# A change to a kernel

A Trainium2 kernel in raw Bass. Each change is traced through the code before it is run; then its result is given, and at the end why.

## The inputs

The reference program's inputs, by name, type and shape:

~~~text
x: float32 [2, 512, 128]
cond_256: float32 [2, 32]
L0_cond_rms_w: float32 [128]
L0_cond_wg_W: float32 [128, 8]
L0_cond_wg_b: float32 [8]
L0_cond_gg_W: float32 [32, 8]
L0_cond_gg_b: float32 [8]
L0_cond_W1: float32 [8, 128, 256]
L0_cond_b1: float32 [8, 256]
L0_cond_W2: float32 [8, 256, 256]
L0_cond_b2: float32 [8, 256]
L0_cond_W3: float32 [8, 256, 128]
L0_cond_b3: float32 [8, 128]
L0_ffn_q_w: float32 [128, 128]
L0_ffn_q_b: float32 [128]
L0_ffn_k_w: float32 [128, 64]
L0_ffn_k_b: float32 [64]
L0_ffn_v_w: float32 [128, 64]
L0_ffn_v_b: float32 [64]
L0_ffn_o_w: float32 [128, 128]
L0_ffn_o_b: float32 [128]
L0_ffn_router_w: float32 [128, 8]
L0_ffn_router_b: float32 [8]
L0_ffn_w1: float32 [8, 128, 256]
L0_ffn_b1: float32 [8, 256]
L0_ffn_w2: float32 [8, 256, 128]
L0_ffn_b2: float32 [8, 128]
L1_cond_Wqkv: float32 [384, 128]
L1_cond_bqkv: float32 [384]
L1_cond_Wout: float32 [128, 128]
L1_cond_bout: float32 [128]
L1_cond_Wc1: float32 [128, 160]
L1_cond_bc1: float32 [128]
L1_cond_Wc2: float32 [16, 128]
L1_cond_bc2: float32 [16]
L1_cond_We1: float32 [128, 32]
L1_cond_be1: float32 [128]
L1_cond_We2: float32 [128, 128]
L1_cond_be2: float32 [128]
L1_cond_ln_g: float32 [128]
L1_cond_ln_b: float32 [128]
L1_ffn_router_w: float32 [16, 128]
L1_ffn_router_b: float32 [16]
L1_ffn_w1: float32 [16, 128, 512]
L1_ffn_b1: float32 [16, 512]
L1_ffn_w2: float32 [16, 512, 128]
L1_ffn_b2: float32 [16, 128]
~~~

## The kernel

This version passes the check below. Parts that the changes do not touch are left out, as marked.

~~~python
import concourse.bass as bass
from concourse import mybir
from contextlib import ExitStack
P = 128
B, S, D = 2, 512, 128
TPB = S // P
NT = B * TPB
EA, MA = 8, 256
EB, MB = 8, 256
EC, MC = 16, 512
CAP = 160
WA = 4 * MA + 4
GA = ((1, 4), (4, 8))
NTA = tuple(2 * (b - a) + EA - 1 for a, b in GA)
S0 = EA + 3
S1 = S0 + NTA[0]
NIA = S1 + NTA[1]
# ... lines 18 to 23 left out
HPG = 4
NG = H // HPG
SL = 32
# ... lines 27 to 30 left out
FI = 0.3 * 0.7
# ... lines 32 to 41 left out
def places(fields):
    at, out = 0, {}
# ... lines 44 to 49 left out
def build(nc, x_tok_d, xT_d, early_d, late_d, sel_d, wa_d, wb_d, wc_d, out_d):
# ... lines 51 to 53 left out
    with ctx:
# ... lines 55 to 114 left out
        NV = B * TPB * H * VW
        v_c = sb("v_c", [P, NV + S])
        vaug = v_c[:, 0:NV].rearrange("p (b t h v) -> p b t h v", b=B, t=TPB, h=H)
        cT = v_c[:, NV:NV + S]
        Kp = sb("Kp", [P, 3, HPG, S], F32R)
# ... lines 120 to 127 left out
        Qs = sb("Qs", [P, 3, S], F32R)
        Qm = sb("Qm", [P, 2, S], F32R)
# ... lines 130 to 145 left out
        fz = sb("fz", [B, D])
        fst = sb("fst", [B, 6])
        fag = sb("fag", [B, 2])
        fsd = sb("fsd", [B, 4])
        fpT = sb("fpT", [P, B])
        fe = sb("fe", [B, S])
# ... lines 152 to 178 left out
        taken = {s: sem("taken_" + s) for s in SLOTS}
        def ps(s):
            a, b = SLOTS[s]
            return PS[:, a, :] if b == a + 1 else PS[:, a:b, :]
# ... lines 183 to 194 left out
        xp_in = [[sem(f"xp_in{g}_{q}") for q in range(TPB)] for g in range(2)]
# ... lines 196 to 200 left out
        field_rT, field_var, field_sd, field_fp = sem("field_rT"), sem("field_var"), sem("field_sd"), sem("field_fp")
        field_mx, field_exp = sem("field_mx"), sem("field_exp")
        H_done, Kp_set, MP_ready, pv_read = sem("high_parts"), sem("Kp_set"), sem("maxima_placed"), sem("exps_used")
# ... lines 204 to 213 left out
        def la(name):
            a, b = LATE_AT[name]
            return late[:, a:b]
        ident = ea("ident")
        filled_at = {}
        def wait_full(eng, key):
            s, n = filled_at[key]
            eng.wait_ge(full[s], n)
            return ps(s)
        def wait_taken(eng, key):
            s, n = filled_at[key]
            eng.wait_ge(taken[s], n)
# ... lines 226 to 228 left out
        def maxima_at(i, place):
            n = 3 if i in (TPB - 1, TPB) else 2
            first = 2 * (i + TPB + 1) + (0 if i < TPB else 1 if i == TPB else 2)
            return [divmod(h, 2) for h in (range(first, first + 1) if place == 0 else range(first + 1, first + n))]
        KEYS = NGB - 3
        def jobs(L, i, place):
            G, kt = divmod(i, TPB)
            more = G + 2 < NGB
            if place == 0:
# ... lines 238 to 244 stand in the diff
                    NG * TPB + 9: [("y", 0)] * L,
                    **({STEPS - 6: [("logits", 0)], STEPS - 4: [("count", 0)]} if L else
                       {STEPS - 4: [("logits", 0)], STEPS - 2: [("weightsT", 0)], STEPS - 1: [("bias", 0)]})}.get(i, [])
            return out + [("stackK", G + 3)] * (kt == TPB - 1 and G + 3 < NGB)
        halves = [("max", m, half) for m in range(TPB) for half in range(2)]
        early_jobs = {1: {(8, 0): [("cT", 0)], (8, 1): [("qk", 0, 0)], (9, 0): [("qk", 0, 1)],
                       (9, 1): [("stackK", 0), ("stackK2", 0)], (10, 1): [("stackQ", 0)], (11, 0): [("v", 0)],
                       (11, 1): [("stackK", 1), ("stackK2", 1)], (12, 1): [("stackQ", 1)], (13, 0): [("tanh", 0)],
                       (13, 1): [("stackK", 2), ("stackK2", 2)], (14, 1): [("place", 0), ("coh", 0)],
                       (15, 0): [("maxT", 0), ("max", TPB, 0)], (15, 1): [("max", TPB, 1)]}}
        for k, half in enumerate(halves):
            at = (11 + k // 2, k % 2)
            early_jobs[1][at] = [half] + early_jobs[1].get(at, [])
        a_jobs = {(1, 0): [("count_a", 0)], (3, 2): [("count_a", 1)], (5, 2): [("gates_a",)],
                  (S0 - 2, 1): [("xp", 0, 0)], (S0 + 1, 1): [("xp", 0, 1)], (S0 + 5, 1): [("xp", 0, 2)],
# ... lines 260 to 279 stand in the diff
            return (0, n - S0) if n < S1 else (1, n - S1)
        def xp_at(g, i):
            return 4 * ((TPB * g + i // 4) % 2) + i % 4
        def weights_of(n):
            return wa[:, n, :] if n < EA else wa_ring[:, (n - S0) % RING, :]
        late_jobs = {0: [("turn", NGB - 1)], 1: [("aoT", B - 1)], 2: [("proj", B - 1)], 3: [("logits", B - 1)],
                     5: [("weightsT", B - 1)], 6: [("bias", B - 1)]}
# ... lines 287 to 303 left out
        def _(pe):
            fills = {s: 0 for s in SLOTS}
            mm = nc.tensor.matmul
            def claim(key, s):
                if fills[s]:
                    pe.wait_ge(taken[s], fills[s])
                fills[s] += 1
                filled_at[key] = (s, fills[s])
                return ps(s)
            def filled(last, key):
                last.then_inc(full[filled_at[key][0]], 1)
# ... lines 315 to 324 left out
            def field(step):
# ... lines 326 to 334 left out
                elif step == 2:
                    pe.wait_ge(field_fp, 1)
# ... lines 337 to 342 left out
            def attention(L):
                hd = HD[L]
                src = c0 if L == 0 else x1
                def cT_(b):
# ... lines 347 to 350 left out
                    transposes((L, "cT", b), "mi", [src[:, b * TPB + t, :] for t in range(TPB)])
                def qk(b, i):
                    wait_taken(pe, (L, "cT", b))
                    w = la("wqk0") if L == 0 else la(("wq1", "wk1")[i])
                    filled(mm(claim((L, "qk", b, i), "mi"), w, cT, start=True, stop=True), (L, "qk", b, i))
                def v(b):
                    wait_taken(pe, (L, "cT", b))
                    p = claim((L, "v", b), "mi")
                    for t in range(TPB):
                        last = mm(p[:, t * P:t * P + H * hd], cT[:, t * P:(t + 1) * P], la("wv0" if L == 0 else "wv1"),
                                  start=True, stop=True)
                    filled(last, (L, "v", b))
                def tanh(b):
                    filled(mm(claim(("tanh", b), "mi"), la("wc1x"), cT, start=True, stop=True), ("tanh", b))
                def coh_(b):
                    wait_taken(pe, ("tanh", b))
                    p = claim(("coh", b), "mi")
                    for t in range(TPB):
                        last = mm(p[:, t * H:(t + 1) * H], tT[:, t * P:(t + 1) * P], la("wc2"), start=True, stop=True)
                    filled(last, ("coh", b))
                def vsum_(b):
                    wait_taken(pe, (L, "v", b))
                    p = claim(("vsum", b), "mi")
                    for t in range(TPB):
                        last = mm(p[:, 0:P], la("ones"), vaug[:, b, t, :, 0:hd], start=(t == 0), stop=(t == TPB - 1))
                    filled(last, ("vsum", b))
                def stack(G, i):
                    b, g = divmod(G, NG)
                    if G == 0:
                        pe.wait_ge(sel_in, 16 * (L + 1))
                    wait_taken(pe, (L, "qk", b, L))
# ... lines 382 to 388 stand in the diff
                    G, qt = divmod(m, TPB)
                    if G >= NGB:
# ... lines 391 to 396 stand in the diff
                        p = claim((L, "max", G, qt, j), slots[j % 2])
                        filled(mm(p, Qs[:, G % 3, qt * P:(qt + 1) * P], Kp[:, G % 3, j, :], start=True, stop=True),
                               (L, "max", G, qt, j))
                def place_maxima(G):
                    pe.wait_ge(MP_ready, L * NGB + G + 1)
                    p = claim((L, "mT", G), "mi")
                    for qt in range(TPB):
                        last = mm(p[:, qt * P:(qt + 1) * P], MP[:, qt, :, :].rearrange("p j s -> p (j s)"), ident_r[:, :],
                                  start=True, stop=True)
                    filled(last, (L, "mT", G))
                def scores(i, jp):
                    G, kt = divmod(i, TPB)
                    if kt == 0 and jp == 0:
# ... lines 410 to 417 stand in the diff
                    b, g = divmod(G, NG)
                    if kt == 0:
                        claim((L, "pv", G), "pv")
                        wait_taken(pe, (L, "v", b))
                    p = ps("pv")
                    for jp in range(2):
                        wait_taken(pe, (L, "s", i, jp))
                    for j in range(HPG):
                        r = 2 * (i % 2) + j // 2
                        last = mm(p[SL * j:SL * j + VW, :], vaug[:, b, kt, g * HPG + j, :], E4[:, r, j % 2, :],
                                  start=(kt == 0), stop=(kt == TPB - 1), tile_position=(0, SL * j))
                    if kt < TPB - 1:
                        last.then_inc(pv_read, 1)
                    else:
                        filled(last, (L, "pv", G))
                def turn(G):
                    wait_taken(pe, (L, "pv", G))
                    transposes((L, "o", G), "mi", [OT[:, q * P:(q + 1) * P] for q in range(TPB)])
                def aoT_(b):
# ... lines 437 to 442 stand in the diff
                        last = mm(p[:, q * P:(q + 1) * P], ao[:, q, :], ident,
                                  start=(L == 0), stop=(L == 0 or q == TPB - 1))
                    filled(last, key)
                def proj(b):
                    wait_taken(pe, (L, "aoT", b))
                    if L == 0:
                        filled(mm(claim(("mla", b), "mi"), la("wo0"), aoT, start=True, stop=True), ("mla", b))
                    else:
                        filled(mm(claim(("yT", b), "mi"), la("wout"), aoT, start=True, stop=True), ("yT", b))
                def y_(b):
                    p = claim(("y", b), "m0" if b else "mi")
                    for t in range(TPB):
                        last = mm(p[:, t * P:(t + 1) * P], aoT[:, t * P:(t + 1) * P], la("wout"), start=True, stop=True)
                    filled(last, ("y", b))
                def logits(b):
                    wait_taken(pe, ("mla" if L == 0 else "yT", b))
                    p = claim((L, "logits", b), "mi")
                    n, src, w = (EB, mlaT, "rb_w") if L == 0 else (EC, yT, "rc_w")
                    for t in range(TPB):
                        T = b * TPB + t
                        last = mm(p[:, t * n:(t + 1) * n], src[:, T * P:(T + 1) * P], la(w), start=True, stop=True)
# ... lines 464 to 466 left out
                def count(b):
                    pe.wait_ge(ohb_ready, b + 1)
                    pe.wait_ge(consts_b, 2)
                    p = claim(("count", b), "mi")
                    for t in range(TPB):
                        T = b * TPB + t
                        for u in range(T + 1):
                            last = mm(p[:, t * EC:(t + 1) * EC], before_b[:, :] if u == T else ones_b[:, :],
                                      ohb[:, u, :], start=(u == 0), stop=(u == T))
                    filled(last, ("count", b))
                def job(name, *at):
# ... lines 478 to 481 left out
                    elif name == "max":
                        maxima(*at)
                    elif name not in ("stackK2", "place", "sum_a"):
                        {"y": y_, "logits": logits, "count": count, "weightsT": lambda b: weightsT("b", b),
                         "bias": lambda b: bias("b", b, la("b2b")), "cT": cT_, "qk": qk, "v": v, "tanh": tanh,
                         "coh": coh_, "vsum": vsum_, "turn": turn,
                         "maxT": place_maxima, "aoT": aoT_, "proj": proj}[name](*at)
# ... lines 489 to 507 left out
                        aoT_(B - 1)
                        keep_warm(3)
                        proj(B - 1)
                        keep_warm(3)
                return {"job": job, "main": main, "values": values}
            pe.wait_ge(early_in, 16)
            p = claim("gb", "mi")
            for b in range(B):
# ... lines 516 to 521 stand in the diff
                    mm(p, wH[:, cols], mH, start=(i == 0), stop=False)
                    mm(p, wL[:, cols], mH, start=False, stop=False)
                    last = mm(p, wH[:, cols], mL, start=False, stop=(i == len(terms) - 1))
                return last
            def a_h1(n):
                g, i = item_a(n)
                if g is None:
                    pe.wait_ge(wa_in[n], 16)
                    x = xT[:, 0:P]
                else:
                    pe.wait_ge(ring_set, n - S0 + 1)
                    wait_taken(pe, ("xp", g, i // 4))
                    x = xpT[:, xp_at(g, i), :]
                p, w = claim(("a1", n), ("p2", "p3")[n % 2]), weights_of(n)
                for c in range(2):
                    last = mm(p[:, c * P:(c + 1) * P], w[:, c * P:(c + 1) * P], x, start=True, stop=True)
                filled(last, ("a1", n))
            def a_h2(n):
                wait_taken(pe, ("a1", n))
                p, w = claim(("a2", n), ("p4", "p5")[n % 2]), weights_of(n)
                for c in range(2):
                    for k in range(2):
                        o = MA + k * MA + c * P
                        last = mm(p[:, c * P:(c + 1) * P], w[:, o:o + P], h1_a[:, n % 3, k, :], start=(k == 0), stop=(k == 1))
                filled(last, ("a2", n))
            def a_out(n):
                wait_taken(pe, ("a2", n))
                p, w = claim(("a3", n), "m0"), weights_of(n)
                for k in range(2):
                    o = 3 * MA + k * P
                    last = mm(p[:, 0:P], h2_a[:, n % 3, k, :], w[:, o:o + P], start=(k == 0), stop=(k == 1))
                filled(last, ("a3", n))
            def count_a(g):
                pe.wait_ge(consts_b, 2)
                pe.wait_ge(oha_ready, g + 1)
                p = claim(("acount", g), "mi")[:, 0:(TPB + 1) * EA].rearrange("p (t e) -> p t e", e=EA)
                mm(p, before_b[:, :], oha[:, g, :, :], start=True, stop=False)
                for u in range(1, TPB + 1):
                    last = mm(p[:, u:, :], ones_b[:, :], oha[:, g, 0:TPB + 1 - u, :], start=False, stop=(u == TPB))
                filled(last, ("acount", g))
            def xp(g, q):
                pe.wait_ge(xp_in[g][q], 16)
                transposes(("xp", g, q), "mi", [xp_tok(g, q)[:, t, :] for t in range(min(4 * q + 4, NTA[g]) - 4 * q)])
# ... lines 565 to 567 left out
            def bias(kind, b, rows):
                wait_taken(pe, (kind, "cwT", b))
                p = claim((kind, "bias", b), "pv" if kind == "a" else "mi")
                for t in range(TPB):
                    last = mm(p[:, t * P:(t + 1) * P], cwT[:, t * P:(t + 1) * P], rows[0:EA, :], start=True, stop=True)
                filled(last, (kind, "bias", b))
            def first_of(L, n, place, free):
                for name, *at in early_jobs[L].get((n, place), []):
                    if name == "max":
                        at.append(("m1" if free % 2 else "m0", "pv"))
                    second["job"](name, *at)
            pe.wait_ge(gate_w_ready, 1)
            p = claim("gl", "m0")
            for t in range(NT):
                last = mm(p[:, t * EA:(t + 1) * EA], xT[:, t * P:(t + 1) * P], wgs[:, :], start=True, stop=True)
            filled(last, "gl")
# ... lines 584 to 590 stand in the diff
                    first["job"](name, *at, *([("m1", "pv")] if name == "max" else []))
            a_h1(0)
            a_h1(1)
            for n in range(NIA + 2):
                for k in a_jobs.get((n, 0), []):
                    a_job(*k)
                if live(n):
                    a_h2(n)
                if live(n - 2):
                    a_out(n - 2)
                for k in a_jobs.get((n, 1), []):
                    a_job(*k)
                if live(n + 2):
                    a_h1(n + 2)
                for k in a_jobs.get((n, 2), []):
# ... lines 606 to 609 left out
            def b_h1(n):
                b, e = divmod(n, EB)
                pe.wait_ge(mla_split, b + 1)
                p = claim(("b1", n), f"s{n % 2}")
                m = slice(b * S, (b + 1) * S)
                for c in range(2):
                    last = split(p[:, c, :], [(wb_high[e], wb_low[e], slice(c * P, (c + 1) * P),
                                               mla_high[:, m], mla_low[:, m])])
                filled(last, ("b1", n))
            def b_out(n):
# ... lines 620 to 622 left out
                p = claim(("b2", n), "m1" if n % 2 else "m0")
# ... lines 624 to 647 left out
                transposes((kind, q), ("pv", "mi")[n % 2], [src[tiles * q + i] for i in range(tiles)])
            def c_h1(e):
# ... lines 650 to 652 left out
                p = claim(("c1", e), f"s{e % 2}")
                for c in range(FC):
                    last = mm(p[:, c // 2, (c % 2) * CAP:(c % 2 + 1) * CAP], wc[e][:, c * P:(c + 1) * P],
                              pkT[:, e * CAP:(e + 1) * CAP], start=True, stop=True)
                filled(last, ("c1", e))
            def c_out(e):
                wait_taken(pe, ("c1", e))
                p = claim(("c2", e), "m1" if e % 2 else "m0")
                for c in range(FC):
                    o = MC + c * P
                    last = mm(p[:, 0:CAP], wc[e][:, o:o + P], hC[:, e % 2, c, :], start=(c == 0), stop=(c == FC - 1))
                filled(last, ("c2", e))
            turns = 0
            for kind, k in c_steps:
                if kind == "h1":
                    c_h1(k)
                elif kind == "out":
# ... lines 670 to 678 left out
                        src = [eoT[:, t * P:(t + 1) * P] for t in range(NST)]
                    turned(kind, k, src, turns)
                    turns += 1
        @block.scalar
        def _(act):
            A = nc.scalar.activation
            def field(step):
                if step == 0:
# ... lines 687 to 699 stand in the diff
            last.then_inc(ssq_done, 1)
            act.wait_ge(var_done, 1)
            A(rstd[:, :], ssq[:, :], ACT.Sqrt).then_inc(sd_done, 1)
            def a_h1(n):
                p, w = wait_full(act, ("a1", n)), weights_of(n)
                if live(n - 3):
                    wait_full(act, ("a2", n - 3))
                for c in range(2):
                    last = A(h1_a[:, n % 3, c, :], p[:, c * P:(c + 1) * P], ACT.Relu, bias=w[:, 4 * MA + c:4 * MA + c + 1])
                last.then_inc(taken[filled_at["a1", n][0]], 1)
            def a_h2(n):
                p, w = wait_full(act, ("a2", n)), weights_of(n)
                if live(n - 3):
                    wait_full(act, ("a3", n - 3))
                for c in range(2):
                    o = 4 * MA + 2 + c
                    last = A(h2_a[:, n % 3, c, :], p[:, c * P:(c + 1) * P], ACT.Relu, bias=w[:, o:o + 1])
                last.then_inc(taken[filled_at["a2", n][0]], 1)
            def a_out(n):
                p = wait_full(act, ("a3", n))[:, 0:P]
                if n < EA:
                    A(y_dense[:, n, :], p, ACT.Copy).then_inc(taken["m0"], 1)
                else:
                    s = n - S0
                    if s >= YRING:
                        act.wait_ge(y_out[s % YRING], 16 * (s // YRING))
                    A(y_a[:, s % YRING, :], p, ACT.Copy).then_inc(taken["m0"], 1)
            def gates_a():
                act.wait_ge(shifted, 1)
                A(pr[:, :, 0:EA], lg[:, :, 0:EA], ACT.Exp).then_inc(expd, 1)
            def xp(g, q):
                p = wait_full(act, ("xp", g, q))
                n, a = min(4 * q + 4, NTA[g]) - 4 * q, xp_at(g, 4 * q)
                A(xpT[:, a:a + n, :].rearrange("p i s -> p (i s)"), p[:, 0:n * P], ACT.Copy).then_inc(taken["mi"], 1)
            def attention(L):
                def cT_(b):
                    p = wait_full(act, (L, "cT", b))
                    A(cT, p, ACT.Copy).then_inc(taken["mi"], 1)
                def qk(b, i):
                    p = wait_full(act, (L, "qk", b, i))
                    hi = kH if i else qH
                    A(hi[:, :], p, ACT.Identity, bias=la("bqk0" if L == 0 else ("bq1", "bk1")[i])).then_inc(H_done, 1)
                def tanh(b):
                    p = wait_full(act, ("tanh", b))
                    A(tT, p, ACT.Tanh, bias=bc1c[:, b:b + 1]).then_inc(taken["mi"], 1)
                def coh_(b):
                    wait_taken(act, ("coh", b))
                    A(coh[:, :, :], coh2[:, b, :, :], ACT.Exp, scale=-1.0).then_inc(coh_e, 1)
                def stackK(G, half):
                    if G >= 3:
                        if half == 0:
                            p = wait_full(act, (L, "stack", G, 0))
                            if L * KEYS + G > 4:
                                act.wait_ge(Kp_set, HPG * (L * KEYS + max(G - 4, 0)))
                            A(Ks[:, G % 2, :], p, ACT.Identity, bias=la("minus")).then_inc(taken["mi"], 1)
                        return
                    p = wait_full(act, (L, "stack", G, 0))
                    for j in (2 * half, 2 * half + 1):
                        r = slice(SL * j, SL * (j + 1))
                        last = A(Kp[r, G % 3, j, :], p[r, :], ACT.Identity, bias=la("minus")[r, :])
                    if half:
# ... lines 761 to 767 stand in the diff
                        Gu, ku = divmod(i - 2, TPB)
                        act.wait_ge(pv_read, (L * NGB + Gu) * (TPB - 1) + ku + 1)
                    p = wait_full(act, (L, "s", i, jp))
                    A(E4[:, 2 * (i % 2) + jp, :, :], p, ACT.Exp, scale=float(HD[L]) ** -0.5).then_inc(taken[f"s{jp}"], 1)
                def take_values(G):
                    p = wait_full(act, (L, "pv", G))
                    A(OT, p, ACT.Copy).then_inc(taken["pv"], 1)
                def aoT_(b):
                    p = wait_full(act, (L, "aoT", b))
                    A(aoT, p, ACT.Copy).then_inc(taken[filled_at[(L, "aoT", b)][0]], 1)
                def proj(b):
                    if L == 0:
                        p = wait_full(act, ("mla", b))
                        A(mlaT[:, b * S:(b + 1) * S], p, ACT.Identity, bias=la("bo0")).then_inc(taken["mi"], 1)
                    else:
                        p = wait_full(act, ("yT", b))
                        A(yT[:, b * S:(b + 1) * S], p, ACT.Identity, bias=la("bout_col")).then_inc(taken["mi"], 1)
                def logits(b):
                    if L == 0:
                        act.wait_ge(shifted, 1 + b + 1)
                        T = slice(b * TPB, (b + 1) * TPB)
                        A(pr[:, T, 0:EB], lg[:, T, 0:EB], ACT.Exp).then_inc(expd, 1)
                def count(b):
                    act.wait_ge(gdiff, b + 1)
                    T = slice(b * TPB, (b + 1) * TPB)
                    A(gate[:, 1, T], gden[:, T], ACT.Exp).then_inc(gexp, 1)
                def job(name, *at):
                    if name in ("stackK", "stackK2"):
                        stackK(at[0], int(name == "stackK2"))
                    elif name in ("cT", "qk", "tanh", "coh", "stackQ", "aoT", "proj", "logits", "count"):
                        {"logits": logits, "count": count, "cT": cT_, "qk": qk, "tanh": tanh, "coh": coh_,
                         "stackQ": stackQ, "aoT": aoT_, "proj": proj}[name](*at)
# ... lines 800 to 808 left out
                            job(*k)
                    if L == 1:
                        take_values(NGB - 1)
                        aoT_(B - 1)
                        proj(B - 1)
                return {"job": job, "main": main, "take_values": take_values}
            first = attention(0)
# ... lines 816 to 823 stand in the diff
            a_h1(1)
# ... lines 825 to 831 stand in the diff
                for k in a_jobs.get((n, 1), []):
                    a_job(*k)
                if live(n + 2):
                    if n + 2 < EA:
                        act.wait_ge(wa_in[n + 2], 16)
                    a_h1(n + 2)
                for k in a_jobs.get((n, 2), []):
                    a_job(*k)
            first["main"]()
            def b_h1(n):
# ... lines 842 to 846 left out
                for c in range(2):
                    o = LATE_AT["b1b"][0] + 2 * e + c
                    last = A(hb[:, c, :], p[:, c, :], ACT.Gelu, bias=late[:, o:o + 1])
# ... lines 850 to 866 left out
            def c_h1(e):
# ... lines 868 to 870 left out
                for c in range(FC):
                    o = LATE_AT["b1c"][0] + FC * e + c
                    last = A(hC[:, e % 2, c, :], p[:, c // 2, (c % 2) * CAP:(c % 2 + 1) * CAP], ACT.Gelu,
                             bias=late[:, o:o + 1])
                last.then_inc(taken[f"s{e % 2}"], 1)
            for kind, k in c_steps:
                if kind == "h1":
                    c_h1(k)
                elif kind != "out" and k % 2:
# ... lines 880 to 885 left out
                    A(to, p, ACT.Copy).then_inc(taken[filled_at[(kind, k)][0]], 1)
        @block.vector
        def _(dve):
            V = nc.vector
            links = [0]
            def link(ins):
                links[0] += 1
                ins.then_inc(dve_chain, 1)
                dve.wait_ge(dve_chain, links[0])
# ... lines 895 to 909 left out
            def softmax8(nth, tiles):
                T = slice(tiles[0], tiles[-1] + 1)
                link(V.reduce_max(rmx[:, T], lg[:, T, 0:8], AX.X))
                V.tensor_tensor(lg[:, T, 0:8], lg[:, T, 0:8], wide(rmx[:, T], 8), ALU.subtract).then_inc(shifted, 1)
# ... lines 914 to 918 left out
            V.tensor_copy(ident_r[:, :], ident).then_inc(consts_r, 1)
            V.tensor_copy(before_b[:, :], ea("before")).then_inc(consts_b, 1)
            V.memset(ones_b[:, :], 1.0).then_inc(consts_b, 1)
            V.tensor_scalar(wgs[:, :], ea("wg"), ea("rms"), None, ALU.mult).then_inc(gate_w_ready, 1)
            dve.wait_ge(ssq_done, 1)
            V.tensor_scalar(ssq[:, :], ssq[:, :], 1.0 / D, 1e-6, ALU.mult, ALU.add).then_inc(var_done, 1)
            p = wait_full(dve, "gb")
            pv = p[:, 0:B * EA].rearrange("p (b e) -> p b e", b=B)
            V.tensor_tensor(gbias[:, :, :], pv, ea("gg_b").unsqueeze(1).to_broadcast([P, B, EA]),
                            ALU.add).then_inc(taken["mi"], 1)
# ... lines 929 to 935 left out
            pv = p[:, 0:NT * EA].rearrange("p (t e) -> p t e", e=EA)
            V.tensor_tensor(lg[:, :, 0:EA], pv, wide(rstd[:, :], EA), ALU.mult).then_inc(taken["m0"], 1)
# ... lines 938 to 942 left out
            def experts_a(g):
# ... lines 944 to 946 left out
                V.tensor_tensor(oha[:, g, a - g * TPB:TPB, :], oh[:, 0, a:T[-1] + 1, 0:EA], oh[:, 1, a:T[-1] + 1, 0:EA],
                                ALU.add).then_inc(oha_ready, 1)
            def places_a(g):
# ... lines 950 to 957 left out
                V.tensor_tensor(rank[:, :, :], p[:, 0:TPB, :], first_at[:, :].unsqueeze(1).to_broadcast([P, TPB, EA]),
                                ALU.add).then_inc(taken["mi"], 1)
# ... lines 960 to 976 left out
            def ring(s, e):
                if s >= RING:
                    wait_full(dve, ("a3", S0 + s - RING))
                V.tensor_copy(wa_ring[:, s % RING, :], wa[:, bass.ds(e, 1), :].rearrange("p a n -> p (a n)")
                              ).then_inc(ring_set, 1)
            def gates_a():
# ... lines 983 to 990 left out
                V.tensor_tensor(cw[:, :, :], cw[:, :, :], lg[:, :, 0:EA], ALU.add).then_inc(cw_ready, B)
            def dense_a(e):
                wait_taken(dve, ("a3", e))
                link(V.scalar_tensor_tensor(c0[:, 0, :], y_dense[:, e, :], cw[:, 0, e:e + 1], c0[:, 0, :], ALU.mult, ALU.add))
            def sum_a(g):
# ... lines 996 to 1008 left out
            V.tensor_tensor(lg[:, :, 0:EA], top8[:, :, :], wide(rmx[:, :], EA), ALU.subtract).then_inc(shifted, 1)
# ... lines 1010 to 1019 left out
            def a_h2(n):
# ... lines 1021 to 1023 left out
                for c in range(2):
                    o = 4 * MA + 2 + c
                    last = V.tensor_scalar(h2_a[:, n % 3, c, :], p[:, c * P:(c + 1) * P], w[:, o:o + 1], 0.0, ALU.add, ALU.max)
                last.then_inc(taken[filled_at["a2", n][0]], 1)
            acc_at = {}
            def combine(kind, n, acc):
                b, e = divmod(n, 8)
                key = ("b2", n)
                p = wait_full(dve, key)
                if e:
                    dve.wait_ge(*acc_at[kind, n - 1])
                for t in range(TPB):
                    T = b * TPB + t
                    last = V.scalar_tensor_tensor(acc[:, T, :], p[:, t * P:(t + 1) * P], cw[:, T, e:e + 1], acc[:, T, :],
                                                  ALU.mult, ALU.add)
                last.then_inc(taken[filled_at[key][0]], 1)
                s, k = filled_at[key]
# ... lines 1041 to 1043 left out
                V.tensor_copy(cwT[:, :], p[0:EA, :]).then_inc(taken["mi"], 1)
            def bias(kind, b, acc):
                p = wait_full(dve, (kind, "bias", b))
                a = acc[:, b * TPB:(b + 1) * TPB, :].rearrange("p t d -> p (t d)")
                if kind == "a":
                    V.tensor_copy(a, p).then_inc(taken[filled_at[(kind, "bias", b)][0]], 1)
                else:
                    dve.wait_ge(x_cond_set, 1)
                    V.tensor_tensor(a, a, p, ALU.add).then_inc(taken[filled_at[(kind, "bias", b)][0]], 1)
                wait_taken(dve, (kind, "bias", b))
            def field(step):
                if step == 1:
                    p = wait_full(dve, "field1")
                    V.tensor_tensor(fz[:, :], p[0:B, 0:P], la("be2")[0:B, :], ALU.add).then_inc(taken["mi"], 1)
                    wait_taken(dve, "field1")
                    link(V.bn_stats(fst[:, :], fz[:, :]))
# ... lines 1060 to 1078 stand in the diff
                    p = wait_full(dve, (L, "qk", b, i))
                    dve.wait_ge(H_done, (b + 1) if L == 0 else B + 2 * b + i + 1)
                    hi, lo = (kH, kL) if i else (qH, qL)
                    bias = la("bqk0" if L == 0 else ("bq1", "bk1")[i])
                    V.scalar_tensor_tensor(lo[:, :], p, bias, hi[:, :], ALU.add, ALU.subtract).then_inc(taken["mi"], 1)
                def v(b):
                    p = wait_full(dve, (L, "v", b))
                    if L == 0 and b == 0:
                        dve.wait_ge(clear0, 1)
                    pvv = p.rearrange("p (t c) -> p t c", t=TPB)[:, :, 0:H * hd]
                    for t in range(TPB):
                        last = V.tensor_tensor(vaug[:, b, t, :, 0:hd], pvv[:, t, :].rearrange("p (h d) -> p h d", d=hd),
                                               la("bv0" if L == 0 else "bv1").rearrange("p (h d) -> p h d", d=hd), ALU.add)
                    last.then_inc(taken["mi"], 1)
                def coh_(b):
                    p = wait_full(dve, ("coh", b))
                    V.tensor_tensor(coh2[:, b, :, :], p[:, 0:TPB * H].rearrange("p (t h) -> p t h", h=H),
                                    la("bc2").unsqueeze(1).to_broadcast([P, TPB, H]), ALU.add).then_inc(taken["mi"], 1)
                def vsum_(b):
                    p = wait_full(dve, ("vsum", b))
                    V.tensor_scalar(vsum[:, b, :], p[0:B, 0:P], ident[0:B, b:b + 1], None,
                                    ALU.mult).then_inc(taken["mi"], 1)
                    dve.wait_ge(coh_e, b + 1)
                    link(V.tensor_scalar(coh[:, :, :], coh[:, :, :], 1e-8 / (1.0 - FI), (1.0 + 1e-8) / (1.0 - FI),
                                         ALU.mult, ALU.add))
                    link(V.reciprocal(coh2[:, b, :, :], coh[:, :, :]))
                def maxima(m, half):
                    G, qt = divmod(m, TPB)
                    if G >= NGB:
                        return
                    for j in (2 * half, 2 * half + 1):
                        key = (L, "max", G, qt, j)
                        p = wait_full(dve, key)
                        V.reduce_max(mx[:, G % 2, qt, j:j + 1], p, AX.X).then_inc(taken[filled_at[key][0]], 1)
                def place(G):
# ... lines 1114 to 1118 left out
                    V.tensor_tensor(MP[:, :, :, 1], mx[:, G % 2, :, :], MP[:, :, :, 0], ALU.subtract).then_inc(MP_ready, 1)
                def put_maxima(G):
                    p = wait_full(dve, (L, "mT", G))
                    V.tensor_tensor(Qm[:, G % 2, :], p, Qs[:, G % 3, :], ALU.add).then_inc(taken["mi"], 1)
# ... lines 1123 to 1136 left out
                def y_(b):
                    p = wait_full(dve, ("y", b))
                    V.tensor_tensor(y[:, b * TPB:(b + 1) * TPB, :], p.rearrange("p (t d) -> p t d", t=TPB),
                                    la("bout").unsqueeze(1).to_broadcast([P, TPB, D]), ALU.add).then_inc(
                        taken[filled_at[("y", b)][0]], 1)
                def logits(b):
# ... lines 1143 to 1146 left out
                    V.tensor_tensor(lg[:, T, 0:n], p[:, 0:TPB * n].rearrange("p (t e) -> p t e", e=n),
                                    la(rb).unsqueeze(1).to_broadcast([P, TPB, n]), ALU.add).then_inc(taken["mi"], 1)
                    wait_taken(dve, (L, "logits", b))
                    if L == 0:
# ... lines 1151 to 1157 left out
                        V.tensor_tensor(cw[:, T, :], cw[:, T, :], wide(rsm[:, T], EB), ALU.mult).then_inc(cw_ready, 1)
                    else:
                        top2(EC, lg, tiles)
                        V.tensor_tensor(ohb[:, T, :], oh[:, 0, T, :], oh[:, 1, T, :], ALU.add).then_inc(ohb_ready, 1)
                        V.tensor_tensor(gden[:, T], top8[:, T, 1], top8[:, T, 0], ALU.subtract).then_inc(gdiff, 1)
                        if b:
                            y_(b)
                def count(b):
# ... lines 1166 to 1168 left out
                    V.tensor_tensor(pr[:, T, :], oh[:, 1, T, :], p, ALU.mult).then_inc(taken["mi"], 1)
# ... lines 1170 to 1184 left out
                    link(V.tensor_tensor(gate[:, :, T], gate[:, :, T], kept[:, :, T], ALU.mult))
                    link(V.tensor_tensor(gden[:, T], gate[:, 0, T], gate[:, 1, T], ALU.add))
                    link(V.tensor_scalar(gden[:, T], gden[:, T], 1e-9, None, ALU.add))
                    link(V.reciprocal(gden[:, T], gden[:, T]))
                    for k in range(2):
                        last = V.tensor_tensor(gate[:, k, T], gate[:, k, T], gden[:, T], ALU.mult)
                    link(last)
                def job(name, *at):
                    if name == "max":
                        maxima(*at)
                    elif name == "place":
                        place(*at)
                    elif name in ("logits", "count", "weightsT", "bias", "qk", "v", "coh", "vsum", "turn", "maxT", "y", "sum_a"):
                        {"y": y_, "logits": logits, "count": count, "weightsT": lambda b: weightsT("b", b),
                         "bias": lambda b: bias("b", b, x1), "qk": qk, "v": v, "coh": coh_, "vsum": vsum_,
                         "sum_a": sum_a, "turn": norm, "maxT": put_maxima}[name](*at)
                def main():
                    for i in range(STEPS):
                        G, kt = divmod(i, TPB)
                        if kt == (TPB - 2 if G else TPB - 1) and G + 1 < NGB:
                            place(G + 1)
# ... lines 1206 to 1209 left out
                        for m in maxima_at(i, 1):
                            maxima(*m)
                        for k in jobs(L, i, 1):
                            job(*k)
                    if L == 1:
                        norm(NGB - 1)
                return {"job": job, "main": main}
            first = attention(0)
# ... lines 1218 to 1225 stand in the diff
                for k in a_jobs.get((n, 0), []):
                    a_job(*k)
# ... lines 1228 to 1234 stand in the diff
                for k in a_jobs.get((n, 1), []) + a_jobs.get((n, 2), []):
                    a_job(*k)
            first["main"]()
            second = attention(1)
            for n in range(NAB):
                combine("b", n, x1)
                for k in late_jobs.get(n, []):
                    first["job"](*k)
# ... lines 1243 to 1249 left out
            for kind, k in c_steps:
                if kind == "out":
                    p = wait_full(dve, ("c2", k))
                    o = LATE_AT["b2c"][0] + k
                    V.tensor_scalar(eoT[:, k * CAP:(k + 1) * CAP], p[:, 0:CAP], late[:, o:o + 1], None, ALU.add).then_inc(
                        taken[filled_at[("c2", k)][0]], 1)
# ... lines 1256 to 1258 left out
                if kind in ("pk", "eo") and k % 2 == 0:
# ... lines 1260 to 1265 left out
                    V.tensor_copy(to, p).then_inc(taken[filled_at[(kind, k)][0]], 1)
# ... lines 1267 to 1276 left out
        def _(sp):
# ... lines 1278 to 1280 left out
            def clear_rows(g):
                n = NTA[g] * D
                sp.dma_start(x_put_d[g].rearrange("(p t) d -> p (t d)", p=P),
                             Kp[:, :, :, :].rearrange("p a j s -> p (a j s)")[:, 0:n].bitcast(F32)).then_inc(x_clear[g], 16)
# ... lines 1285 to 1297 left out
            def results(g):
                for i in range(NTA[g]):
                    n = (S0, S1)[g] + i
                    wait_taken(sp, ("a3", n))
                    sp.dma_start(y_put_d[g][i * P:(i + 1) * P, :], y_a[:, (n - S0) % YRING, :]
                                 ).then_inc(y_out[(n - S0) % YRING], 16)
# ... lines 1304 to 1317 left out
            wait_taken(sp, (1, "pv", B * NG - 1))
# ... lines 1319 to 1334 left out
        def _(pool):
# ... lines 1336 to 1339 left out
            nc.gpsimd.memset(Kp[:, :, :, :].rearrange("p a j s -> p (a j s)").bitcast(F32), 0.0).then_inc(keys_clear, 1)
# ... lines 1341 to 1365 left out
            def place_keys(L, groups):
                for G in groups:
                    wait_taken(pool, (L, "stack", G, 0))
                    for j in range(HPG):
                        rows = slice(SL * j, SL * (j + 1))
                        nc.gpsimd.tensor_copy(Kp[rows, G % 3, j, :], Ks[rows, G % 2, :]).then_inc(Kp_set, 1)
# ... lines 1372 to 1376 left out
            nc.gpsimd.tensor_tensor(x1[:, :, :], x_tok[:, :, :], c0[:, :, :], ALU.add).then_inc(x_cond_set, 1)
# ... lines 1378 to 1380 left out
            for e in range(EB):
                pool.wait_ge(wb_high_set, e + 1)
                nc.gpsimd.tensor_tensor(wb_low[e], wb[:, e, 0:MB], wb_high[e], ALU.subtract).then_inc(wb_split, 1)
            def part_mla(b):
# ... lines 1385 to 1388 left out
                nc.gpsimd.tensor_tensor(mla_low[:, m], mlaT[:, m], mla_high[:, m], ALU.subtract).then_inc(mla_split, 1)
# ... lines 1390 to 1392 left out
            wait_full(pool, (0, "stack", B * NG - 1, 1))
# ... lines 1394 to 1477 left out
    for L in range(2):
# ... lines 1479 to 1509 left out
~~~

## The check

Each version is built for the chip and then run in the instruction-level simulator with its race detector on. The run must end, and the outputs must be finite and agree with the reference within bounds. A version can fail by a data race, a semaphore race, a deadlock, NaN or inf, wrong values, a read of memory that it has not written, or a refusal by the build. The simulator fills memory that was never written with NaN and refuses most reads of bytes that still belong to an earlier tile.

## Change 1, to the kernel above

~~~diff
--- before.py
+++ after.py
@@ -238,7 +238,7 @@
                 return {0: [("stackK2", G + 2)] * (more and G > 0), 1: [("stackQ", G + 2)] * more,
                         2: [("turn", G - 1)] * (G > 0),
                         3: [("maxT", G + 1)] * (G + 1 < NGB)}[kt]
-            out = ({3: [("sum_a", 1)], 4: [("cT", 1)], 6: [("qk", 1, 0)], 9: [("v", 1)]},
+            out = ({5: [("sum_a", 1), ("cT", 1)], 6: [("qk", 1, 0)], 9: [("v", 1)]},
                    {1: [("vsum", 0)], 2: [("cT", 1)], 5: [("qk", 1, 0)], 6: [("qk", 1, 1)], 9: [("tanh", 1)],
                     10: [("coh", 1)], 13: [("v", 1)], 14: [("vsum", 1)]})[L].get(i, [])
             out += {NG * TPB + 5: [("aoT", 0)], NG * TPB + 6: [("proj", 0)],
@@ -260,20 +260,22 @@
                   (S0 + 9, 1): [("xp", 0, 3)], (S1 - 3, 0): [("xp", 1, 0)], (S1 + 1, 1): [("xp", 1, 1)],
                   (S1 + 5, 1): [("xp", 1, 2)], (S1 + 9, 1): [("xp", 1, 3)],
                   (12, 2): [("weightsT_a", 0)], (13, 2): [("bias_a", 0)], (14, 2): [("weightsT_a", 1)],
-                  (15, 2): [("bias_a", 1)], (14, 0): [("field", 0)], (16, 0): [("field", 1)],
-                  (18, 0): [("field", 2)], (20, 0): [("field", 3)],
+                  (15, 2): [("bias_a", 1)], (13, 0): [("field", 0)], (15, 0): [("field", 1)], (17, 0): [("field_sd",)],
+                  (18, 0): [("field_fp",)], (20, 0): [("field", 2)], (22, 0): [("field", 3)], (22, 2): [("field_exp",)],
+                  (24, 0): [("field_norm",)],
                   **{(16 + k, 2): [("dense_a", 2 * k), ("dense_a", 2 * k + 1)] for k in range(EA // 2)},
-                  (31, 1): [("sum_a", 0)], (31, 2): [("cT", 0)], (32, 0): [("qk", 0, 0)], (32, 2): [("v", 0)],
-                  (33, 0): [("stackK", 0), ("stackK2", 0)], (33, 2): [("stackQ", 0)],
-                  **{(34 + k // 2, 2 * (k % 2)): [half] for k, half in enumerate(halves)}}
-        a_jobs[34, 2] += [("stackK", 1), ("stackK2", 1)]
-        a_jobs[35, 2] += [("stackQ", 1)]
-        a_jobs[37, 2] += [("place", 0)]
-        a_jobs[38, 2] = [("stackK", 2), ("stackK2", 2), ("maxT", 0)]
-        a_jobs[39, 2] = [("max", TPB, 0), ("max", TPB, 1)]
-        A_ONLY = ("count_a", "gates_a", "xp", "weightsT_a", "bias_a", "field", "dense_a", "sum_a")
+                  (34, 0): [("sum_a", 0)], (34, 2): [("cT", 0)], (35, 2): [("qk", 0, 0), ("v", 0)],
+                  (36, 2): [("stackK", 0), ("stackQ", 0), ("stackK2", 0)],
+                  (37, 2): [("max", 0, 0), ("max", 0, 1), ("stackK", 1), ("stackK2", 1)],
+                  (38, 2): [("max", 1, 0), ("max", 1, 1), ("stackQ", 1)],
+                  (39, 2): [("max", 2, 0), ("max", 2, 1), ("stackK", 2), ("stackK2", 2)],
+                  (40, 2): [("max", 3, 0), ("max", 3, 1), ("place", 0), ("max", TPB, 0), ("maxT", 0), ("max", TPB, 1)]}
+        A_ONLY = ("count_a", "gates_a", "xp", "weightsT_a", "bias_a", "field", "field_sd", "field_fp", "field_exp",
+                  "field_norm", "dense_a", "sum_a")
         def live(n):
             return 0 <= n < EA or S0 <= n < NIA
+        def h2_by_vector(n):
+            return S0 <= n < NIA - 4
         def item_a(n):
             if n < EA:
                 return None, n
@@ -382,7 +384,7 @@
                     hi, lo = ((kH, kL), (qH, qL))[i] if L else (qH, qL)
                     w = (2, 0)[i]
                     key = (L, "stack", G, i)
-                    p = claim(key, "mi")
+                    p = claim(key, "pv" if L == 0 and G == 0 and i else "mi")
                     mm(p, sel[:, g, w, :], hi[:, :], start=True, stop=False)
                     filled(mm(p, sel[:, g, w + 1, :], lo[:, :], start=False, stop=True), key)
                 def maxima(m, half, slots=("m0", "m1")):
@@ -391,6 +393,8 @@
                         return
                     if qt == 0 and half == 0:
                         wait_taken(pe, (L, "stack", G, 1))
+                    if qt == 0 and half == 1 and G < 3:
+                        wait_taken(pe, (L, "stack", G, 0))
                     if qt == 0 and G >= 3:
                         pe.wait_ge(Kp_set, HPG * (L * KEYS + G - 3) + 2 * (half + 1))
                     for j in (2 * half, 2 * half + 1):
@@ -410,8 +414,9 @@
                         wait_taken(pe, (L, "mT", G))
                     p = claim((L, "s", i, jp), f"s{jp}")
                     for j in range(2):
-                        last = mm(p[:, j, :], Kp[:, G % 3, 2 * jp + j, kt * P:(kt + 1) * P], Qm[:, G % 2, :],
-                                  start=True, stop=True)
+                        r = slice(SL * (2 * jp + j), SL * (2 * jp + j + 1))
+                        last = mm(p[:, j, :], Kp[r, G % 3, 2 * jp + j, kt * P:(kt + 1) * P], Qm[r, G % 2, :],
+                                  start=True, stop=True, tile_position=(r.start, 0))
                     filled(last, (L, "s", i, jp))
                 def values(i):
                     G, kt = divmod(i, TPB)
@@ -437,6 +442,7 @@
                     key = (L, "aoT", b)
                     p = claim(key, "m1" if L and b else "mi")
                     if L == 1:
+                        pe.wait_ge(field_exp, 1)
                         mm(p, vsum[:, b, :], fe[:, :], start=True, stop=False)
                     wait_taken(pe, (L, "o", (b + 1) * NG - 1))
                     for q in range(TPB):
@@ -516,6 +522,8 @@
                 a0 = EARLY_AT["cond_rep"][0] + b * P
                 last = mm(p[:, b * EA:(b + 1) * EA], early[:, a0:a0 + P], ea("gg"), start=True, stop=True)
             filled(last, "gb")
+            for _ in range(10):
+                mm(ps("p5")[:, 0:P], ident, ident, start=True, stop=True)
             pe.wait_ge(xT_in, 16)
             def split(p, terms):
                 for i, (wH, wL, cols, mH, mL) in enumerate(terms):
@@ -584,7 +592,7 @@
             first = attention(0)
             def a_job(name, *at):
                 if name in A_ONLY:
-                    if name not in ("gates_a", "dense_a", "sum_a"):
+                    if name in ("count_a", "xp", "field", "weightsT_a", "bias_a"):
                         {"count_a": count_a, "xp": xp, "field": field, "weightsT_a": lambda b: weightsT("a", b),
                          "bias_a": lambda b: bias("a", b, ea("b3a"))}[name](*at)
                 else:
@@ -687,13 +695,13 @@
                     p = wait_full(act, "field0")
                     A(rT[:, :], p[:, 0:B], ACT.Relu, bias=la("be1")).then_inc(field_rT, 1)
                     A(bc1c[:, :], p[:, B:2 * B], ACT.Identity, bias=la("bc1")).then_inc(taken["mi"], 1)
-                elif step == 1:
-                    act.wait_ge(field_var, 1)
-                    A(fsd[:, 1:2], fsd[:, 0:1], ACT.Sqrt).then_inc(field_sd, 1)
-                elif step == 3:
-                    act.wait_ge(field_mx, 1)
-                    p = wait_full(act, "field3")
-                    A(fe[:, :], p[0:B, :], ACT.Exp, bias=fsd[:, 2:3], accum_out=fsd[:, 3:4]).then_inc(field_exp, 1)
+            def field_sd_():
+                act.wait_ge(field_var, 1)
+                A(fsd[:, 1:2], fsd[:, 0:1], ACT.Sqrt).then_inc(field_sd, 1)
+            def field_exp_():
+                act.wait_ge(field_mx, 1)
+                p = wait_full(act, "field3")
+                A(fe[:, :], p[0:B, :], ACT.Exp, bias=fsd[:, 2:3], accum_out=fsd[:, 3:4]).then_inc(taken["mi"], 1)
             act.wait_ge(x_in, 16)
             for t in range(NT):
                 last = A(squares[:, t, :], x_tok[:, t, :], ACT.Square, accum_out=ssq[:, t:t + 1])
@@ -761,7 +769,7 @@
                         last.then_inc(taken["mi"], 1)
                 def stackQ(G):
                     p = wait_full(act, (L, "stack", G, 1))
-                    A(Qs[:, G % 3, :], p, ACT.Copy).then_inc(taken["mi"], 1)
+                    A(Qs[:, G % 3, :], p, ACT.Copy).then_inc(taken[filled_at[(L, "stack", G, 1)][0]], 1)
                 def exps(i, jp):
                     G, kt = divmod(i, TPB)
                     if jp == 0 and kt != 1 and i:
@@ -816,8 +824,8 @@
             def a_job(name, *at):
                 if name not in A_ONLY:
                     first["job"](name, *at)
-                elif name in ("gates_a", "xp", "field"):
-                    {"gates_a": gates_a, "xp": xp, "field": field}[name](*at)
+                elif name in ("gates_a", "xp", "field", "field_sd", "field_exp"):
+                    {"gates_a": gates_a, "xp": xp, "field": field, "field_sd": field_sd_, "field_exp": field_exp_}[name](*at)
             act.wait_ge(wa_in[0], 16)
             a_h1(0)
             act.wait_ge(wa_in[1], 16)
@@ -825,7 +833,7 @@
             for n in range(NIA + 2):
                 for k in a_jobs.get((n, 0), []):
                     a_job(*k)
-                if n < EA:
+                if live(n) and not h2_by_vector(n):
                     a_h2(n)
                 if live(n - 2):
                     a_out(n - 2)
@@ -1060,19 +1068,21 @@
                     link(V.bn_aggr(fag[:, :], fst[:, :]))
                     V.tensor_scalar(fsd[:, 0:1], fag[:, 1:2], 1e-5, None, ALU.add).then_inc(field_var, 1)
                 elif step == 2:
-                    dve.wait_ge(field_sd, 1)
-                    link(V.reciprocal(fsd[:, 2:3], fsd[:, 1:2]))
-                    link(V.tensor_scalar(fz[:, :], fz[:, :], fag[:, 0:1], fsd[:, 2:3], ALU.subtract, ALU.mult))
-                    link(V.tensor_tensor(fz[:, :], fz[:, :], la("ln_g")[0:B, :], ALU.mult))
-                    V.tensor_tensor(fz[:, :], fz[:, :], la("ln_b")[0:B, :], ALU.add).then_inc(field_fp, 1)
                     p = wait_full(dve, "field2")
                     V.tensor_copy(fpT[:, :], p[:, 0:B]).then_inc(taken["mi"], 1)
                 elif step == 3:
                     p = wait_full(dve, "field3")
                     V.tensor_reduce(fsd[:, 2:3], p[0:B, :], AX.X, ALU.max, negate=True).then_inc(field_mx, 1)
-                    dve.wait_ge(field_exp, 1)
-                    link(V.reciprocal(fsd[:, 3:4], fsd[:, 3:4]))
-                    V.tensor_scalar(fe[:, :], fe[:, :], fsd[:, 3:4], FI, ALU.mult, ALU.mult).then_inc(taken["mi"], 1)
+            def field_fp_():
+                dve.wait_ge(field_sd, 1)
+                link(V.reciprocal(fsd[:, 2:3], fsd[:, 1:2]))
+                link(V.tensor_scalar(fz[:, :], fz[:, :], fag[:, 0:1], fsd[:, 2:3], ALU.subtract, ALU.mult))
+                link(V.tensor_tensor(fz[:, :], fz[:, :], la("ln_g")[0:B, :], ALU.mult))
+                V.tensor_tensor(fz[:, :], fz[:, :], la("ln_b")[0:B, :], ALU.add).then_inc(field_fp, 1)
+            def field_norm():
+                wait_taken(dve, "field3")
+                link(V.reciprocal(fsd[:, 3:4], fsd[:, 3:4]))
+                V.tensor_scalar(fe[:, :], fe[:, :], fsd[:, 3:4], FI, ALU.mult, ALU.mult).then_inc(field_exp, 1)
             def attention(L):
                 hd = HD[L]
                 def qk(b, i):
@@ -1218,8 +1228,9 @@
             def a_job(name, *at):
                 if name not in A_ONLY:
                     first["job"](name, *at)
-                elif name in ("weightsT_a", "bias_a", "field", "dense_a", "sum_a"):
+                elif name in ("weightsT_a", "bias_a", "field", "field_fp", "field_norm", "dense_a", "sum_a"):
                     {"weightsT_a": lambda b: weightsT("a", b), "bias_a": lambda b: bias("a", b, c0), "field": field,
+                     "field_fp": field_fp_, "field_norm": field_norm,
                      "dense_a": dense_a, "sum_a": sum_a}[name](*at)
             following = expert(RING)
             for n in range(EA, NIA + 2):
@@ -1228,7 +1239,7 @@
                 s = n - 3 - S0 + RING
                 if RING <= s < sum(NTA):
                     ring(s, following)
-                if S0 <= n < NIA:
+                if h2_by_vector(n):
                     a_h2(n)
                 if RING <= s < sum(NTA) - 1:
                     following = expert(s + 1)
~~~

### Trace

1. Hunks in order.
 - `jobs`: L=0 `sum_a 1` and `cT 1` move to i=5.
 - `a_jobs`: new places for the field steps and for the opening of attention 0; new names in `A_ONLY`; `h2_by_vector`.
 - `stack`: (0, stack, 0, 1) goes to slot `pv`.
 - `maxima`: an added wait for G<3.
 - `scores`: 32-row operands with `tile_position=(r.start, 0)`.
 - `aoT_`: a wait on `field_exp`.
 - Ten matmuls into `p5`.
 - PE dispatch list.
 - ACT: `field_sd_`, `field_exp_`; `stackQ` increments the slot it used; dispatch; ACT `a_h2` for the last items.
 - DVE: field split into `field_fp_` and `field_norm`; dispatch; DVE `a_h2` only where `h2_by_vector`.

2. Numbers: NTA = (13, 15), S0=11, S1=24, NIA=39, and the loop runs to n=40. The new `a_jobs` keys are checked for one overwriting another. xp(0,1..3) are at (12,1), (16,1), (20,1); xp(1,·) at (21,0), (25,1), (29,1), (33,1); dense at (16..19,2). Field uses (13,0), (15,0), (17,0), (18,0), (20,0), (22,0), (22,2), (24,0). None coincide, and the last key is (40,2), inside the range.

3. Does the field chain cross-wait?
 - PE step 1 at (15,0), DVE adds `field_var` at (15,0), ACT `field_sd_` at (17,0), DVE `field_fp_` at (18,0), PE step 2 at (20,0) on `field_fp`, DVE copy at (20,0), PE step 3 at (22,0), DVE max at (22,0), ACT Exp at (22,2), DVE norm at (24,0). Each waiter stands at or after its producer.
 - DVE's (22,0) job precedes its `ring` call at n=22, while PE at n=21 runs a_h1(23), needing `ring_set` 13, that is s=12. DVE sets s=12 at n=26-RING. The RING line is left out, but the old DVE job (16,0) had the same demand (s=6 at n=20-RING, needed by n=15), so RING=4 would have hung the passing code. With at least 5, s=12 is set by n=21. This closes.

4. Who frees `field3`? DVE reduces it and adds `field_mx`; ACT waits for that, reads the bank, and adds `taken["mi"]`. Both readers are ordered before the next `mi` claim, xp(1,1) at (25,1). `field_norm` does `wait_taken(dve, "field3")`, so `fe` and the accumulator are written before they are read. `fsd[:, 2:3]` is rewritten by the max only after `field_fp_`'s linked reads. `fe` final: DVE adds `field_exp`, and the new `pe.wait_ge(field_exp, 1)` stands before `mm(p, vsum..., fe...)`. The old cover by `taken["mi"]` is replaced by exactly that line.

5. ACT `a_h2` for n=35..38. Its guard is `live(n) and not h2_by_vector(n)`, DVE's is n=11..34, so each item is done once. `h2_a[:, 35 % 3]` was written by DVE at n=32 and read by PE for a3(32); ACT waits full a3(32), which PE issues at n=34. The bias column in `wa_ring` is covered: PE waited `ring_set` before a1, and DVE overwrites only after full a3 of that item, which needs taken a2. a3(35) at PE n=37 needs ACT's n=35 work, which waits on nothing later. No cycle.

6. Slot `pv` for the first stackQ. Its claim waits for bias_a 1 (DVE, (15,2)). ACT order at (36,2): stackK writes Kp j=0,1, stackQ writes Qs and adds `taken["pv"]`, stackK2 writes j=2,3 and adds `taken["mi"]`. PE's max(0,0) waits on taken (0, stack, 0, 1). Does that cover Kp j=0,1, which carry no increment? They precede stackQ on ACT, and the Trainium skill's PSUM page calls the ScalarE queue strict FIFO with increments fired on completion. So j=0,1 are covered. Kp j=2,3 come after stackQ, and the pv count says nothing about `mi`; the added line `if qt == 0 and half == 1 and G < 3: wait_taken(pe, (L, "stack", G, 0))` covers them. DVE's `put_maxima` reads Qs behind PE's wait, through full mT.

7. The opening order by engine.
 - (34,0) sum_a 0, (34,2) cT, (35,2) qk then v, all before stack.
 - (37,2) max 0 in m1 and pv: the pv claim waits for stackQ's increment, and DVE frees by `filled_at`.
 - (38,2) stackQ 1 in `mi`; (39,2) stackK 2.
 - (40,2): PE runs max 3, max(4,0), maxT on `MP_ready` 1, max(4,1). DVE runs max 3, place, max(4,0), put_maxima, max(4,1). The same order; of the maxima, `place` depends only on max 0..3.
 - max(4,·) is G=1 and uses Qs and Kp slot 1, ready since (38,2) and (37,2). In `main`, `maxima_at(0,0)` starts at 10, m=5, so m=4 is neither skipped nor repeated. stackQ 2 comes at i=1 as before.

8. `scores`: are the values kept? Kp for head j is nonzero only in rows 32j..32j+31 (memset, then row-limited writes), so dropping the other rows drops zeros times Qm, finite since mT wrote all partitions. Start partitions match the tile row for both operands. The Trainium skill's PSUM page warns of two row tiles writing one bank. j=0 and j=1 go to `p[:, 0, :]` and `p[:, 1, :]`, 512 fp32 each, separate banks; jp chooses s0 or s1; a refill waits for ACT's `taken`. Each bank sees one row tile between releases. Legal.

9. The `p5` matmuls: `ident` is in `early`, after `early_in`; nobody reads the output. The first p5 claim is a2(1), on the same engine with start=True. `SLOTS` is left out, but at that time only `gb` in `mi` is live. No fault shown.

10. Moved i=5 jobs: DVE sum_a 1, PE transposes, ACT writes cT. v(0), the previous reader of cT, is far earlier on PE. qk(1,0) at i=6 is unmoved and follows cT. The same place in every engine's list, so no cycle.

11. Forecast: no fault found. The riskiest access is max(0,1) reading Kp j=2,3 after stackQ moved to `pv`, closed by the added `wait_taken` on (L, stack, G, 0). What remains uncertain is the left-out slot table and gather waits. A pass is expected.

Verdict before the run: it passes the check (chance of passing: 86 in 100).

### Result

The version passed the check. It also gave the right result on a Trainium2 chip.

## Why change 1 passed

A near version failed with a data race:

~~~text
RaceCondition: Single-core race (core 0)
READ(Kp) without proper synchronization with prior op WRITE(Kp) which is Activation instruction #152, but this READ is only synchronized with Activation instructions through #151.
Prior Instruction I-3578 : ACT Activation wait:S[full_mi]>=21 out=[dt.float32r@Kp_set+394240:[[6144, 32], [1, 512]]] in=[dt.float32@PS_set+265728:[[4096, 32], [1, 512]], dt.float32@late_set+196023:[[3016, 32], [1, 1]], 1, 0] func=ActivationFunctionType.Identity 
[cut]
~~~

From that version to this one:

~~~diff
--- before.py
+++ after.py
@@ -394,4 +394,6 @@
                     if qt == 0 and half == 0:
                         wait_taken(pe, (L, "stack", G, 1))
+                    if qt == 0 and half == 1 and G < 3:
+                        wait_taken(pe, (L, "stack", G, 0))
                     if qt == 0 and G >= 3:
                         pe.wait_ge(Kp_set, HPG * (L * KEYS + G - 3) + 2 * (half + 1))
~~~

The place most open to a break is the first read of `Kp` for heads 2 and 3. On ACT, `stackK` writes heads 0 and 1, `stackQ` writes `Qs`, then `stackK2` writes heads 2 and 3 and increments `taken["mi"]`. The change puts the first Q stack in `pv`, so PE's wait on `(L, "stack", G, 1)` is met by `stackQ`, before `stackK2` has run. The added `wait_taken(pe, (L, "stack", G, 0))` in half 1 covers the later writes.

The near version lacks only that wait. Its message names a `Kp` write of 32 partitions by 512, ACT #152, against a read synchronized through #151. Likely #151 is `stackQ`, #152 is `stackK2`'s head-2 write, and the reader is the head-2 maxima matmul; the message does not name the reader.

In the kernel before the change, `(37, 2)` had no maxima before both K halves: `stackK`, `stackK2` stood at `(33, 0)` and `stackQ` at `(33, 2)`, so the Q wait covered all four heads.

The rule comes from the code and the message: a wait covers a same-queue instruction only up to the one that increments. ScalarE's strict FIFO, a skill-page fact, extends it backwards to heads 0 and 1, never forwards.

The trace in hindsight. The forecast was right. Step 6 decided it: it placed `stackK2` after `stackQ` on ACT and closed the gap with the added wait, which the near version's run confirms. Step 9 rested on the left-out `SLOTS`, and step 3 on a left-out `RING`, bounded there through the passing code's own demand. The pass settles these for the simulator, along with the left-out gather waits; the chip run gave right results too.

To carry over. When a tile moves to another slot and its producers are reordered on one engine, list which writes precede the increment that each consumer waits for; writes issued after it need a wait of their own.
